# A change to a kernel

A Trainium2 kernel in Tile. Each change is traced through the code before it is run; then its result is given, and at the end why.

## The inputs

From the reference program:

~~~python
kernel_name = 'mk_adaln_ffn_d1_seqx_r4_1ecc4f'
~~~

The reference program's inputs, by name, type and shape:

~~~text
x: float32 [8, 256, 1024]
itok_B_2_6: int32 [8]
L0_cond_W_gate: float32 [2752, 1024]
L0_cond_W_up: float32 [2752, 1024]
L0_cond_W_down: float32 [1024, 2752]
L0_cond_A_gate: float32 [1, 16, 16, 1024]
L0_cond_B_gate: float32 [1, 16, 2752, 16]
L0_cond_A_up: float32 [1, 16, 16, 1024]
L0_cond_B_up: float32 [1, 16, 2752, 16]
L0_cond_A_down: float32 [1, 16, 16, 2752]
L0_cond_B_down: float32 [1, 16, 1024, 16]
L0_ffn_W_gate: float32 [1024, 8]
L0_ffn_b_gate: float32 [8]
L0_ffn_W_e: float32 [8, 1024, 1024]
L0_ffn_b_e: float32 [8, 1024]
~~~

## The kernel

This version passes the check below. Parts that the changes do not touch are left out, as marked.

~~~python
from contextlib import ExitStack
import concourse.bass as bass
import concourse.tile as tile
from concourse import mybir
from concourse.masks import make_identity
from concourse._compat import with_exitstack
F32 = mybir.dt.float32
I32 = mybir.dt.int32
BF16 = mybir.dt.bfloat16
AF = mybir.ActivationFunctionType
ALU = mybir.AluOpType
AX = mybir.AxisListType
P = 128
PSUM = bass.MemoryType.PSUM
B, S, H, F = 8, 256, 1024, 2752
R, RANK = 16, 16
E, TOP_K = 8, 2
T = B * S
KC = H // P
TH = T // 2
NB = 512
NTH = TH // P
FC = F // P
TAIL = FC
TW = F - FC * P
GROUPS = [[FC - 1, TAIL]] + [list(range(c, c + 4)) for c in range(0, FC - 1, 4)]
GW = [sum(TW if c == TAIL else P for c in g) for g in GROUPS]
C_OFF, C_MASK = 0, 2
C_TAIL = C_MASK + 2
C_TRI = C_TAIL + 4
C_IOTA = C_TRI + E * E
C_TOK = C_IOTA + P
C_THR = C_TOK + TOP_K * T // P
C_ROW = C_THR + T // P
C_ALL = C_ROW + 2
NT = (TOP_K * T + E * (P - 1)) // P
NTP = NT + 1
NSURE = TOP_K * T // P + E // 2
WROW = KC * NB + NB
NSLOT = 3
SKIP = 1 << 20
@with_exitstack
def tile_lora_glu_then_moe(ctx: ExitStack, tc: tile.TileContext, a: dict, out: bass.AP):
    nc = tc.nc
    const = ctx.enter_context(tc.tile_pool(name="const", bufs=1))
    dramp = ctx.enter_context(tc.tile_pool(name="rows", bufs=1, space=bass.MemoryType.DRAM))
    c0 = ctx.enter_context(ExitStack())
    xp = c0.enter_context(tc.tile_pool(name="x", bufs=1))
    wp = c0.enter_context(tc.tile_pool(name="w", bufs=2))
    actp = c0.enter_context(tc.tile_pool(name="act", bufs=2))
    condp = c0.enter_context(tc.tile_pool(name="cond", bufs=1))
    up = c0.enter_context(tc.tile_pool(name="u", bufs=2))
    lp = c0.enter_context(tc.tile_pool(name="lora", bufs=1))
    psp = ctx.enter_context(tc.tile_pool(name="ps", bufs=8, space=PSUM))
    def psum(name):
        return psp.tile([P, NB], F32, tag="ps", name=name)
    add, sub = ALU.add, ALU.subtract
    def vop(dst, x, y, op):
        nc.vector.tensor_tensor(dst, x, y, op)
    def pop(dst, x, y, op):
        nc.gpsimd.tensor_tensor(dst, x, y, op)
    xt = {}
    def load_x(h, eng, blocks):
        for kh, q in blocks:
            xt[h, kh, q] = xp.tile([P, KC // 2, NB], F32, tag=f"x{kh}{q}", name=f"x{h}_{kh}{q}")
            eng.dma_start(
                xt[h, kh, q].rearrange("p k t -> p (k t)"), a["xq"][h * 4 + kh * 2 + q]
            )
    def sums_x(h):
        t1, t2, t3 = (
            xp.tile([P, KC // 2, NB], F32, tag=f"xt{i}", name=f"xt{h}_{i}") for i in (1, 2, 3)
        )
        b11, b12, b21, b22 = (xt[h, kh, q] for kh, q in ((0, 0), (0, 1), (1, 0), (1, 1)))
        vop(t1, b12, b11, sub)
        vop(t2, b22, t1, sub)
        vop(t3, b22, b12, sub)
        xt[h, "ops"] = (b11, b21, b22, t1, t2, t3)
        return b12, b21, t2
    def last_sum_x(h, s):
        b12, b21, t2 = s
        vop(b12, b21, t2, sub)
        xt[h, "ops"] += (b12,)
    gu_w, d_w = {}, {}
    def sums_w(kind, raw, n, name):
        a11, a12, a22, a21 = (raw[:, i, :n] for i in range(4))
        s2, s3, s4 = (
            wp.tile([P, 2 * P if kind == "d" else NB], F32, tag=f"{kind}s{i}", name=f"{name}_s{i}", bufs=1)[:, :n]
            for i in (2, 3, 4)
        )
        pop(s3, a11, a21, sub)
        pop(a21, a21, a22, add)
        pop(s2, a21, a11, sub)
        pop(s4, a12, s2, sub)
        return a11, a12, a22, a21, s2, s3, s4
    def load_gu(h, c):
        raw = wp.tile([P, 4, NB], F32, tag="gu", name=f"wgu{h}_{c}")
        if c == TAIL:
            nc.sync.dma_start(
                raw.rearrange("p i n -> p (i n)")[:, : KC * P], a["W_tail"]
            )
            gu_w[h, c] = raw
            return
        nc.sync.dma_start(raw.rearrange("p i n -> p (i n)"), a["W_gu"][c])
        gu_w[h, c] = sums_w("gu", raw, NB, f"wgu{h}_{c}")
    def load_d(h, g, i):
        n = len(GROUPS[g]) // 2 * P
        raw = wp.tile([P, 4, 2 * P], F32, tag="d", name=f"wd{h}_{g}_{i}")
        nc.sync.dma_start(
            raw.rearrange("p i n -> p (i n)")[:, : 4 * n], a[f"W_d{g}"][i]
        )
        raw = raw.rearrange("p i n -> p (i n)")[:, : 4 * n].rearrange("p (i n) -> p i n", n=n)
        d_w[h, g, i] = sums_w("d", raw, n, f"wd{h}_{g}_{i}")
    idx = const.tile([P, 2], I32, name="idx")
    nc.scalar.dma_start(idx, a["idx"])
    ctab = const.tile([P, C_ALL], F32, name="ctab")
# ... lines 116 to 119 left out
    utri = const.tile([P, P], F32, name="utri")
    nc.scalar.dma_start(utri, a["utri"])
    comb = const.tile([P, P], F32, name="comb")
    nc.scalar.dma_start(comb, a["comb"])
    wgate = const.tile([P, KC, 32], F32, name="wgate")
    nc.scalar.dma_start(wgate.rearrange("p k e -> p (k e)"), a["W_router"])
    bgate = const.tile([P, E], F32, name="bgate")
    nc.scalar.dma_start(bgate, a["b_router"].partition_broadcast(P))
    ident = const.tile([P, P], F32, name="ident")
    make_identity(nc, ident)
    ones = const.tile([P, P], F32, name="ones")
    nc.vector.memset(ones, 1.0)
    cond_rows = dramp.tile([T, H], F32, name="cond_rows")
    idf = const.tile([P, 2], F32, name="idf")
    wrap = const.tile([P, 2], F32, name="wrap")
# ... lines 135 to 138 left out
    rowf = const.tile([P, 2, 2], F32, name="rowf")
    rowi = const.tile([P, 2, 2], I32, name="rowi")
# ... lines 141 to 145 left out
    rows = {(m, h): rowi[:, i, h : h + 1] for i, m in enumerate(("gu", "d")) for h in range(2)}
    def gather(dst, table, row):
        return nc.gpsimd.indirect_dma_start(
            out=dst,
            out_offset=None,
            in_=table,
            in_offset=bass.IndirectOffsetOnAxis(ap=row, axis=0),
        )
    def masked(dst, src):
        nc.vector.tensor_tensor(
            dst.rearrange("p (b s) -> p b s", s=S),
            src.rearrange("p (b s) -> p b s", s=S),
            ctab[:, C_MASK : C_MASK + 2].unsqueeze(2).to_broadcast([P, 2, S]),
            ALU.mult,
        )
    lora = {}
    def load_lora_gu(h):
        lora[h, "raw"] = lp.tile([P, H], F32, tag="raw", name=f"raw_gu{h}")
        gather(lora[h, "raw"], a["A_gu"], rows["gu", h])
    def load_lora_d(h):
        lora[h, "bd"] = lp.tile([P, H], F32, tag="bd", name=f"bd{h}")
        gather(lora[h, "bd"], a["B_d"], rows["d", h])
    def load_lora_group(h, g):
        w = GW[g]
        t = lp.tile([P, NB], F32, tag="bgu", name=f"bgu{h}_{g}", bufs=2)[:, :w]
        gather(t, a[f"B_gu{g}"], rows["gu", h])
        lora[h, "bgu", g] = t
        t = lp.tile([P, NB], F32, tag="ad", name=f"ad{h}_{g}")[:, :w]
        gather(t, a[f"A_d{g}"], rows["d", h])
        lora[h, "ad", g] = t
    def lora_aT(h):
        raw = lora[h, "raw"]
        aT = lora[h, "aT"] = lp.tile([P, KC, P], F32, tag="aT", name=f"aT{h}")
        for k0 in range(0, KC, 4):
            ps = psum(f"ps_aT{h}_{k0}")
            for k in range(4):
                nc.tensor.transpose(
                    ps[:, k * P : (k + 1) * P], raw[:, (k0 + k) * P : (k0 + k + 1) * P], ident
                )
            nc.scalar.copy(aT[:, k0 : k0 + 4, :].rearrange("p k r -> p (k r)"), ps)
    def lora_t(h):
        aT = lora[h, "aT"]
        ps = psum(f"ps_t{h}")
# ... lines 189 to 198 left out
        lora[h, "t"] = lp.tile([P, NB], F32, tag="t", name=f"t{h}")
        masked(lora[h, "t"], ps)
    def lora_rows(banks, w, t):
        for q in range(4):
            strip = slice(32 * q, 32 * q + 32)
            nc.tensor.matmul(
                banks[q],
                w[q][strip, :],
                t[strip, :],
                start=False,
                stop=True,
                skip_group_check=True,
            )
    def products(name, A, X, n, between=None):
        def prod(label, ai, xi, bank=None, stop=True):
            ps = psum(f"ps_{name}{label}") if bank is None else bank
            for j in range(n):
                nc.tensor.matmul(
                    ps,
                    A(ai, j),
                    X(xi, j),
                    start=(j == 0 and bank is None),
                    stop=(j == n - 1 and stop),
                    skip_group_check=True,
                )
            return ps
        p1 = prod("1", 0, 0, stop=False)
        u2 = up.tile([P, NB], F32, tag="u2", name=f"u2_{name}")
        nc.scalar.copy(u2, p1)
        p5 = prod("5", 3, 3, stop=False)
        if between is not None:
            between()
        p6 = prod("6", 4, 4)
        vop(u2, p6, u2, add)
        p7 = prod("7", 5, 5)
        u3 = up.tile([P, NB], F32, tag="u3", name=f"u3_{name}")
        vop(u3, p7, u2, add)
        vop(u2, p5, u2, add)
        prod("2", 1, 1, bank=p1, stop=False)
        p4 = prod("4", 2, 6, stop=False)
        p3 = prod("3", 6, 2, stop=False)
        return p1, p3, p4, p5, u3, u2
    acts = {}
    def act_tile(h, c, q):
        acts[h, c, q] = actp.tile([P, NB], F32, tag=f"a{q}", name=f"a{h}_{c}_{q}", bufs=6)
        return acts[h, c, q]
    def gate(sg, g):
        nc.scalar.activation(sg, g, AF.Sigmoid)
        vop(sg, g, sg, ALU.mult)
    def gate_up(h, g, c, between=None):
        bgu = lora[h, "bgu", g]
        at = GROUPS[g].index(c) * P
# ... lines 251 to 253 left out
        A, X = gu_w.pop((h, c)), xt[h, "ops"]
        X = lambda i, j: xt[h, "ops"][i][:, j, :]
# ... lines 256 to 259 left out
        for q, (lo, hi) in enumerate((((None, p1), (p4, u3)), ((p3, u4), (p5, u3)))):
            sg = up.tile([P, NB], F32, tag=f"sg{q}", name=f"sg{h}_{c}_{q}")
            if q == 0:
                gate(sg, p1)
                c21 = up.tile([P, NB], F32, tag="c21", name=f"c21_{h}_{c}", bufs=1)
# ... lines 265 to 271 left out
    def gate_up_tail(h, g, bgu):
        w = gu_w.pop((h, TAIL)).rearrange("p i n -> p (i n)")
        for q in range(2):
            b = lp.tile([P, 2, TW], F32, tag="btail", name=f"btail{h}_{q}")
# ... lines 276 to 290 left out
            sg = up.tile([P, NB], F32, tag=f"sg{q}", name=f"sgt{h}_{q}")
            gate(sg[:TW], ps[:TW])
            u = up.tile([P, NB], F32, tag="u3", name=f"ut{h}_{q}")
# ... lines 294 to 298 left out
    def act_sums(h, g, j):
        n = len(GROUPS[g]) // 2
        ca, cb = GROUPS[g][j], GROUPS[g][j + n]
        b11, b12, b21, b22 = acts[h, ca, 0], acts[h, ca, 1], acts[h, cb, 0], acts[h, cb, 1]
        t1, t2, t3, t4 = (
            actp.tile([P, NB], F32, tag=f"at{i}", name=f"at{h}_{g}_{j}_{i}") for i in range(4)
        )
        vop(t1, b12, b11, sub)
        vop(t2, b22, t1, sub)
        vop(t3, b22, b12, sub)
        vop(t4, b21, t2, sub)
        sums_a[h, g, j] = (b11, b21, b22, t1, t2, t3, t4)
    def lora_adT(h, g):
        raw, chunks = lora[h, "ad", g], GROUPS[g]
        aT = lora[h, "adT", g] = lp.tile([P, 4, 64], F32, tag="adT", name=f"adT{h}_{g}")
        ps = psum(f"ps_adT{h}_{g}").rearrange("p (j r) -> p j r", r=P)
        full = len(chunks) - (chunks[-1] == TAIL)
        for j, c in enumerate(chunks):
            w = TW if c == TAIL else P
            nc.tensor.transpose(ps[:w, j, :], raw[:, j * P : j * P + w], ident)
        nc.scalar.copy(aT[:, :full, :], ps[:, :full, :64])
        if full < len(chunks):
            nc.gpsimd.memset(aT[TW:, full, :], 0.0)
            nc.scalar.copy(aT[:TW, full, :], ps[:TW, full, :64])
    def lora_td(h, g):
        chunks, aT = GROUPS[g], lora[h, "adT", g]
        ps = psum(f"ps_td{h}_{g}")
# ... lines 326 to 336 left out
        if g == 0:
            lora[h, "td"] = lp.tile([P, NB], F32, tag="td", name=f"td{h}")
# ... lines 339 to 341 left out
    def lora_td_all(h):
        ps = psum(f"ps_tds{h}")
        nc.tensor.matmul(ps, comb, lora[h, "td"], start=True, stop=True)
        masked(lora[h, "td"], ps)
    cond = {}
    def down(h, g, i, between=None):
        n, last = len(GROUPS[g]) // 2, g == len(GROUPS) - 1
        A = d_w.pop((h, g, i))
# ... lines 350 to 356 left out
        if g == 0:
            for o in range(2):
                for q in range(2):
                    cond[h, 2 * i + o, q] = condp.tile(
# ... lines 361 to 376 left out
        for d, ps in ((d12, p3), (d21, p4), (d22, p5)):
            vop(d, ps, d, add)
    sel = const.tile([P, 2 * NTH, E], F32, name="sel")
    def router_part(h, i):
        ps = psum(f"ps_route{h}_{i}")
        for q in range(4):
            c = 2 * i + q // 2
            nc.tensor.matmul(
                ps[32 * q : 32 * q + 32, :], wgate[:, c, :], cond[h, c, q % 2], start=True, stop=True
            )
        if i == 0:
            lora[h, "lgT"] = up.tile([P, NB], F32, tag="c21", name=f"lgT{h}", bufs=1)
            nc.vector.tensor_copy(lora[h, "lgT"], ps)
        else:
            vop(lora[h, "lgT"], ps, lora[h, "lgT"], add)
    def router(h):
        ps = psum(f"ps_logit{h}")
# ... lines 394 to 397 left out
        parts = ps.rearrange("p (c m q e) -> p q c m e", m=2, q=2, e=32)
        lg = const.tile([P, 2, 4, E], F32, tag="lg", name=f"lg{h}")
# ... lines 400 to 410 left out
        beats, ties = (
            up.tile([P, NB], F32, tag=tag, name=f"{tag}cmp{h}").rearrange(
# ... lines 413 to 421 left out
        rank = const.tile([P, NTH, E], F32, tag="rank", name=f"rank{h}")
# ... lines 423 to 426 left out
    def rows_part(h, i):
        for t in range(0, NTH, 2):
# ... lines 429 to 436 left out
            row = up.tile([P, 2, 2 * P], F32, tag=f"sg{t // 2 % 2}", name=f"row{h}_{i}_{t}")
# ... lines 438 to 446 left out
    NG, NI = len(GROUPS), KC // 2
    x_sums = {}
    for h in range(2):
        done = set()
        def group_loads(g):
            if g < NG and (h, "bgu", g) not in lora:
                load_lora_group(h, g)
        def one_gate_up(g, c, between=None):
            if c in done or c == TAIL:
                return
            done.add(c)
            if (h, c) not in gu_w:
                load_gu(h, c)
            gate_up(h, g, c, between)
        def begin():
            if h == 0:
                lora_aT(h)
            lora_t(h)
            load_gu(h, TAIL)
            gate_up_tail(h, 0, lora[h, "bgu", 0][:, P : P + TW])
            last_sum_x(h, x_sums[h])
            if h == 1:
                finish(0)
        def finish(h):
            router_part(h, NI - 1)
            router(h)
            rows_part(h, NI - 1)
        for g, chunks in enumerate(GROUPS):
            group_loads(g)
            if g == 0:
# ... lines 477 to 491 left out
            if h == 0 and g == 1:
                written = [
                    tc.keep_in_program_order(nc.gpsimd.dma_start(o, x))
                    for o, x in ((out[:T, :], a["x"]), (out[T:, :], a["x"][:P, :]))
                ]
                load_lora_gu(1)
            if h == 0 and last:
                load_x(1, nc.gpsimd, ((0, 0), (0, 1), (1, 1), (1, 0)))
            for i in range(NI):
                load_d(h, g, i)
                def between():
                    if i == 0:
                        lora_td_all(h)
                    else:
                        router_part(h, i - 1)
                        rows_part(h, i - 1)
                down(h, g, i, between if last else None)
                if h == 0 and last and i == 1:
                    lora_aT(1)
# ... lines 511 to 514 left out
                load_lora_d(1)
    finish(1)
    c0.close()
    rp = ctx.enter_context(tc.tile_pool(name="routing", bufs=1))
    NTT = T // P
    NK = TOP_K * NTT
    def rt(shape, name, dt=F32):
        return rp.tile(shape, dt, name=name)
    sel2 = sel.rearrange("p t e -> p (t e)")
    ps = psum("ps_within")
    nc.tensor.matmul(ps[:, :P], utri, sel2, start=True, stop=True)
    within = ps[:, :P].rearrange("p (t e) -> p t e", e=E)
    ps = psum("ps_total")
    nc.tensor.matmul(ps[:, :P], ones, sel2, start=True, stop=True)
    total = ps[:, :P].rearrange("p (t e) -> p t e", e=E)
    scan = [rt([P, 2 * NTT, E], f"scan{i}") for i in range(2)]
# ... lines 531 to 545 left out
    nc.vector.tensor_tensor(
        over,
        count.unsqueeze(2).to_broadcast([P, E, NTT]),
        ctab[:, C_THR : C_THR + NTT].unsqueeze(1).to_broadcast([P, E, NTT]),
        ALU.is_gt,
    )
    ntile = rt([P, E], "ntile")
    nc.vector.tensor_reduce(ntile, over, AX.X, ALU.add)
    before = rt([P, E, E], "before")
    nc.vector.tensor_tensor(
        before,
        ntile.unsqueeze(1).to_broadcast([P, E, E]),
        ctab[:, C_TRI:C_IOTA].rearrange("p (e j) -> p e j", j=E),
        ALU.mult,
    )
    base = rt([P, E], "base")
    nc.vector.tensor_reduce(base, before, AX.X, ALU.add)
    ends = rt([P, E], "ends")
    nc.vector.tensor_tensor(ends, base, ntile, ALU.add)
    ntiles = rt([P, 1], "ntiles", I32)
    nc.vector.tensor_copy(ntiles, ends[:, E - 1 : E])
    endrow = rt([P, E], "endrow")
    nc.vector.scalar_tensor_tensor(endrow, base, float(P), count, ALU.mult, ALU.add)
    pos = rt([P, NTT, E], "pos")
    nc.vector.tensor_tensor(pos, within, incl, ALU.add)
    nc.vector.tensor_tensor(pos, pos, total, ALU.subtract)
    base128 = rt([P, E], "base128")
    nc.vector.tensor_scalar(base128, base, float(P), None, ALU.mult)
    nc.vector.tensor_tensor(
        pos, pos, base128.unsqueeze(1).to_broadcast([P, NTT, E]), ALU.add
    )
    nc.vector.tensor_tensor(pos, pos, sel, ALU.mult)
    slot = rt([P, TOP_K, NTT], "slot")
    both = rt([P, NTT], "both")
    nc.vector.tensor_reduce(slot[:, 1, :], pos, AX.X, ALU.max)
    nc.vector.tensor_reduce(both, pos, AX.X, ALU.add)
    nc.vector.tensor_tensor(slot[:, 0, :], both, slot[:, 1, :], ALU.subtract)
    sloti = rt([P, NK], "sloti", I32)
    tilei = rt([P, NK], "tilei", I32)
    tilef = rt([P, NK], "tilef")
    lane = rt([P, NK], "lane")
    slot2 = slot.rearrange("p k t -> p (k t)")
    nc.vector.tensor_copy(sloti, slot2)
    nc.vector.tensor_scalar(tilei, sloti, 7, None, ALU.arith_shift_right)
    nc.vector.tensor_copy(tilef, tilei)
    nc.vector.scalar_tensor_tensor(lane, tilef, -float(P), slot2, ALU.mult, ALU.add)
    lane1 = rt([P, NK, P], "lane1", BF16)
    tile1 = rt([P, NK, NTP], "tile1", BF16)
    tok1 = rt([P, NK, 2, NTP], "tok1", BF16)
    nc.vector.tensor_tensor(
        tile1,
        tilef.unsqueeze(2).to_broadcast([P, NK, NTP]),
        ctab[:, C_IOTA : C_IOTA + NTP].unsqueeze(1).to_broadcast([P, NK, NTP]),
        ALU.is_equal,
    )
    nc.vector.tensor_scalar(
        tok1[:, :, 0, :], tile1, ctab[:, C_ROW : C_ROW + 1], None, ALU.mult
    )
    nc.gpsimd.tensor_tensor(
        tok1[:, :, 1, :],
        tile1,
        ctab[:, C_TOK : C_TOK + NK].unsqueeze(2).to_broadcast([P, NK, NTP]),
        ALU.mult,
    )
    ps = psum("ps_token")
    for c in range(0, NK, 8):
        nc.vector.tensor_tensor(
            lane1[:, c : c + 8, :],
            lane[:, c : c + 8].unsqueeze(2).to_broadcast([P, 8, P]),
            ctab[:, C_IOTA : C_IOTA + P].unsqueeze(1).to_broadcast([P, 8, P]),
            ALU.is_equal,
        )
        for j in range(c, c + 8):
            nc.tensor.matmul(
                ps[:, : 2 * NTP],
                lane1[:, j, :],
                tok1[:, j, :, :].rearrange("p i t -> p (i t)"),
                start=(j == 0),
                stop=(j == NK - 1),
            )
    token = rt([P, NTP], "token")
    nc.vector.tensor_copy(token, ps[:, :NTP])
    nc.vector.scalar_tensor_tensor(
        token, ps[:, NTP : 2 * NTP], float(P), token, ALU.mult, ALU.add
    )
    nc.vector.tensor_scalar(token, token, float(P), -1.0, ALU.subtract, ALU.max)
    tokf = rt([P, NTP], "tokf")
    nc.vector.tensor_scalar(tokf, token, 0.0, None, ALU.max)
    gidx = rt([P, NTP], "gidx", I32)
    nc.vector.tensor_copy(gidx, tokf)
    empty = rt([P, NTP], "empty")
    nc.vector.tensor_scalar(
        empty, token, 0.0, ctab[:, C_ROW + 1 : C_ROW + 2], ALU.is_lt, ALU.mult
    )
    nc.vector.tensor_tensor(empty, token, empty, ALU.add)
    sidx = rt([P, NTP], "sidx", I32)
    nc.vector.tensor_copy(sidx, empty)
    begun = rt([P, NTP, E], "begun")
    nc.vector.tensor_tensor(
        begun,
        ctab[:, C_IOTA : C_IOTA + NTP].unsqueeze(2).to_broadcast([P, NTP, E]),
        base.unsqueeze(1).to_broadcast([P, NTP, E]),
        ALU.is_ge,
    )
    left = rt([P, NTP, E], "left")
    nc.vector.scalar_tensor_tensor(
        left,
        ctab[:, C_IOTA : C_IOTA + NTP].unsqueeze(2).to_broadcast([P, NTP, E]),
        -float(P),
        endrow.unsqueeze(1).to_broadcast([P, NTP, E]),
        ALU.mult,
        ALU.add,
    )
    nc.vector.tensor_tensor(left, left, begun, ALU.mult)
    nrowf = rt([P, NTP], "nrowf")
    nc.vector.tensor_reduce(nrowf, left, AX.X, ALU.max)
    nc.vector.tensor_scalar(nrowf, nrowf, 0.0, float(P), ALU.max, ALU.min)
    nrow = rt([P, NTP], "nrow", I32)
    nc.vector.tensor_copy(nrow, nrowf)
    past = rt([P, NTP, E - 1], "past")
    nc.vector.tensor_tensor(
        past,
        ctab[:, C_IOTA : C_IOTA + NTP].unsqueeze(2).to_broadcast([P, NTP, E - 1]),
        ends[:, : E - 1].unsqueeze(1).to_broadcast([P, NTP, E - 1]),
        ALU.is_ge,
    )
    expert = rt([P, NTP], "expert")
    nc.vector.tensor_reduce(expert, past, AX.X, ALU.add)
    wrow = rt([P, NTP], "wrow")
    nc.vector.tensor_scalar(
        wrow, expert, float(P), ctab[:, C_ROW : C_ROW + 1], ALU.mult, ALU.add
    )
    held = rt([P, NTP], "held")
    nc.vector.tensor_tensor(
        held[:, NSLOT:], expert[:, NSLOT:], expert[:, :-NSLOT], ALU.is_equal
    )
    nc.vector.scalar_tensor_tensor(
        wrow[:, NSLOT:], held[:, NSLOT:], float(SKIP), wrow[:, NSLOT:], ALU.mult, ALU.add
    )
    widx = rt([P, NTP], "widx", I32)
    nc.vector.tensor_copy(widx, wrow)
    wep = ctx.enter_context(tc.tile_pool(name="we", bufs=1))
    gp = ctx.enter_context(tc.tile_pool(name="gathered", bufs=3))
    wslot = [
        [wep.tile([P, WROW], F32, name=f"we{i}_{nh}") for nh in range(2)] for i in range(NSLOT)
    ]
    def indirect(dst, src, col, **kw):
        return nc.gpsimd.indirect_dma_start(
            out=dst,
            out_offset=None,
            in_=src,
            in_offset=bass.IndirectOffsetOnAxis(ap=col, axis=0),
            **kw,
        )
    gathered = {}
    issued = []
    def load_rows(i):
        gathered[i] = gp.tile([P, H], F32, tag="g", name=f"g{i}")
        issued.append(indirect(gathered[i], cond_rows, gidx[:, i : i + 1]))
    def load_w(i):
        for nh in range(2):
            issued.append(
                indirect(
                    wslot[i % NSLOT][nh],
                    a[f"W_e{nh}"],
                    widx[:, i : i + 1],
                    bounds_check=E * P - 1,
                    oob_is_err=False,
                )
            )
    def transposed(i):
        g = gathered.pop(i)
        gT = gp.tile([P, KC, P], F32, tag="gT", name=f"gT{i}")
        for k0 in range(0, KC, 4):
            ps = psum(f"ps_g{i}_{k0}")
            for k in range(4):
                nc.tensor.transpose(
                    ps[:, k * P : (k + 1) * P], g[:, (k0 + k) * P : (k0 + k + 1) * P], ident
                )
            nc.scalar.copy(gT[:, k0 : k0 + 4, :].rearrange("p k t -> p (k t)"), ps)
        return gT
    def products(i, gT, parts):
        w, n, cols = wslot[i % NSLOT], P // parts, H // max(parts, 2)
        y = gp.tile([P, H], F32, tag="y", name=f"y{i}_{parts}")
        for half in range(2 if parts == 1 else 1):
            strips = [(half, slice(0, P))] if parts == 1 else [
                (j, slice(j * n, (j + 1) * n)) for j in range(parts)
            ]
            ps = psum(f"ps_e{i}_{parts}_{half}")
            for k in range(KC):
                for j, lanes in strips:
                    nh, c = divmod(j * cols, NB)
                    nc.tensor.matmul(
                        ps[lanes, :cols],
                        gT[:, k, :n],
                        w[nh][:, k * NB + c : k * NB + c + cols],
                        start=(k == 0),
                        stop=(k == KC - 1),
                    )
            z = gp.tile([P, NB], F32, tag="z", name=f"z{i}_{parts}_{half}")
            for j, lanes in strips:
                nh, c = divmod(j * cols, NB)
                nc.vector.tensor_tensor(
                    z[lanes, :cols],
                    ps[lanes, :cols],
                    w[nh][lanes, KC * NB + c : KC * NB + c + cols],
                    ALU.add,
                )
                nc.scalar.activation(
                    y[:n, j * cols : (j + 1) * cols], z[lanes, :cols], AF.Relu, scale=1.0 / TOP_K
                )
        added = nc.gpsimd.indirect_dma_start(
            out=out,
            out_offset=bass.IndirectOffsetOnAxis(ap=sidx[:n, i : i + 1], axis=0),
            in_=y[:n],
            in_offset=None,
            compute_op=ALU.add,
        )
        for w in written:
            tc.add_manual_dep(
                added.ins,
                w.ins.name,
                mybir.DependencyInfo(mybir.DependencyClass.Sync, mybir.DependencyReason.DATA),
                reason="the output's rows",
            )
        for ins in issued:
            tc.add_manual_dep(
                added.ins,
                ins.ins.name,
                mybir.DependencyInfo(mybir.DependencyClass.NoSync, mybir.DependencyReason.DATA),
                reason="loads go first",
            )
        return added
    def one_tile(i, gT):
        if i == 0:
            return [products(i, gT, 1)]
        n = nc.values_load(
            nrow[:1, i : i + 1], skip_runtime_bounds_check_because="clamped on VectorE"
        )
        done = []
        with tc.If(n > P // 2) as full:
            done.append(products(i, gT, 1))
        with full.Else():
            with tc.If(n > P // 4) as half:
                done.append(products(i, gT, 2))
            with half.Else():
                done.append(products(i, gT, 4))
        return done
    tiles = nc.values_load(ntiles[:1, :1], min_val=TOP_K * T // P, max_val=NT)
    AHEAD = 3
    for i in range(AHEAD):
        load_rows(i)
        if i < NSLOT - 1:
            load_w(i)
    gT = {i: transposed(i) for i in range(2)}
    with ExitStack() as nested:
        for i in range(NT):
            if i >= NSURE:
                nested.enter_context(tc.If(tiles > i))
            if i + AHEAD < NT:
                load_rows(i + AHEAD)
            if i + NSLOT - 1 < NT:
                load_w(i + NSLOT - 1)
            written = one_tile(i, gT.pop(i))
            issued.clear()
            if i + 2 < NT:
                gT[i + 2] = transposed(i + 2)
def kernel(
    x, itok_B_2_6,
    L0_cond_W_gate, L0_cond_W_up, L0_cond_W_down,
    L0_cond_A_gate, L0_cond_B_gate, L0_cond_A_up, L0_cond_B_up, L0_cond_A_down, L0_cond_B_down,
    L0_ffn_W_gate, L0_ffn_b_gate, L0_ffn_W_e, L0_ffn_b_e,
):
    import numpy as np
    import concourse.bacc as bacc
    from concourse.bass_utils import run_bass_kernel_spmd
    def rows_of_A(m):
        return np.asarray(m)[0].reshape(R * RANK, -1)
    def rows_of_B(m):
        return np.asarray(m)[0].transpose(0, 2, 1).reshape(R * RANK, -1)
    p = np.arange(P)
    strip = p // 32
    ctab = np.zeros((P, C_ALL), np.float32)
    ctab[:, C_OFF] = p % RANK + (strip >= 2) * (R * RANK)
    ctab[:, C_OFF + 1] = p % RANK
    ctab[:, C_MASK : C_MASK + 2] = 0.5 * ((p // RANK)[:, None] % 2 == np.arange(2))
    ctab[:, C_TAIL : C_TAIL + 4] = strip[:, None] == np.arange(4)
    ctab[:, C_TRI:C_IOTA] = (np.arange(E)[None, :] < np.arange(E)[:, None]).reshape(-1)
    ctab[:, C_IOTA:C_TOK] = p
    ctab[:, C_TOK:C_THR] = np.tile(np.arange(T // P) + 1, TOP_K)
    ctab[:, C_THR:C_ROW] = np.arange(T // P) * P
    ctab[:, C_ROW] = p
    ctab[:, C_ROW + 1] = T + 1 + p
    batch = (strip % 2) * 2 + (p // RANK) % 2
    batch = np.stack([batch, batch + 4], axis=1)
    def blocks(m, rows, cols):
        m = m[rows]
        return m.reshape(-1, P, m.shape[1])[:, :, cols].transpose(1, 0, 2).reshape(P, -1)
    xf = np.asarray(x).reshape(T, H)
    xT = xf.T
    A_gu = np.concatenate([rows_of_A(L0_cond_A_gate), rows_of_A(L0_cond_A_up)])
    B_gu = np.concatenate([rows_of_B(L0_cond_B_gate), rows_of_B(L0_cond_B_up)])
    A_d = rows_of_A(L0_cond_A_down)
    WgT, WuT = np.asarray(L0_cond_W_gate).T, np.asarray(L0_cond_W_up).T
    WdT = np.concatenate(
        [np.asarray(L0_cond_W_down).T, np.zeros(((FC + 1) * P - F, H), np.float32)]
    )
    router = np.zeros((H, 32), np.float32)
    router[:, :E] = np.asarray(L0_ffn_W_gate)
    K0, K1 = slice(0, H // 2), slice(H // 2, H)
    ins = {
        "ctab": ctab,
        "idx": np.asarray(itok_B_2_6)[batch],
        "x": xf,
        "xq": np.stack(
            [
                blocks(xT, k, slice(t0, t0 + NB))
                for h in range(2)
                for k in (K0, K1)
# ... lines 865 to 869 left out
        "W_gu": np.stack(
            [
                np.concatenate(
                    [
                        blocks(w, k, slice(c * P, (c + 1) * P))
                        for w, k in ((WgT, K0), (WgT, K1), (WuT, K1), (WuT, K0))
                    ],
                    axis=1,
                )
                for c in range(FC)
            ]
        ),
        "W_tail": blocks(
            np.concatenate([WgT[:, FC * P :], WuT[:, FC * P :]], axis=1), slice(0, H), slice(0, P)
        ),
        "W_router": blocks(router, slice(0, H), slice(0, 32)),
        "b_router": np.asarray(L0_ffn_b_gate),
        "comb": (p[:, None] % 64 == p[None, :] % 64).astype(np.float32),
        "utri": (p[:, None] < p[None, :]).astype(np.float32),
    }
    for nh in range(2):
        hs = slice(nh * NB, (nh + 1) * NB)
        w = np.asarray(L0_ffn_W_e)[:, :, hs].reshape(E, KC, P, NB).transpose(0, 2, 1, 3)
        b = np.broadcast_to(np.asarray(L0_ffn_b_e)[:, None, hs], (E, P, NB))
        ins[f"W_e{nh}"] = np.concatenate([w.reshape(E, P, KC * NB), b], axis=2).reshape(E * P, WROW)
    for g, chunks in enumerate(GROUPS):
        f = np.concatenate([np.arange(c * P, min((c + 1) * P, F)) for c in chunks])
        ins[f"B_gu{g}"] = B_gu[:, f]
        ins[f"A_d{g}"] = A_d[:, f]
        n = len(chunks) // 2
        fa, fb = (
            np.concatenate([np.arange(c * P, (c + 1) * P) for c in cs])
            for cs in (chunks[:n], chunks[n:])
        )
        ins[f"W_d{g}"] = np.stack(
            [
                np.concatenate(
                    [
                        blocks(WdT, f, slice((2 * i + o) * P, (2 * i + o + 1) * P))
                        for o, f in ((0, fa), (0, fb), (1, fb), (1, fa))
                    ],
                    axis=1,
                )
                for i in range(KC // 2)
            ]
        )
    nc = bacc.Bacc("TRN2", target_bir_lowering=False, num_devices=1)
    arrays, aps = {}, {}
    for name, v in ins.items():
        v = np.ascontiguousarray(v)
        arrays[f"in_{name}"] = v
        aps[name] = nc.dram_tensor(
            f"in_{name}", v.shape, mybir.dt.from_np(v.dtype), kind="ExternalInput"
        ).ap()
    out = nc.dram_tensor("out", (T + P, H), F32, kind="ExternalOutput").ap()
    with tile.TileContext(nc) as tc:
        tile_lora_glu_then_moe(tc, aps, out)
    r = run_bass_kernel_spmd(nc, [arrays], core_ids=[0])
    return r.results[0]["out"][:T].reshape(B, S, H)
~~~

## The check

Each version is built for the chip and then run in the instruction-level simulator with its race detector on. The run must end, and the outputs must be finite and agree with the reference within bounds. A version can fail by a data race, a semaphore race, a deadlock, NaN or inf, wrong values, a read of memory that it has not written, or a refusal by the build. The simulator fills memory that was never written with NaN and refuses most reads of bytes that still belong to an earlier tile. Tile gives a tile its slot at its first write; tiles of one tag take their slots in the order in which the code first writes them, while other ready work may be reordered; a deadlock over slots is found when the kernel is built.

## Change 1, to the kernel above

~~~diff
--- before.py
+++ after.py
@@ -36,9 +36,8 @@
 NT = (TOP_K * T + E * (P - 1)) // P
 NTP = NT + 1
 NSURE = TOP_K * T // P + E // 2
-WROW = KC * NB + NB
-NSLOT = 3
-SKIP = 1 << 20
+WB = KC // 2 * NB
+WROW = 4 * WB + H
 @with_exitstack
 def tile_lora_glu_then_moe(ctx: ExitStack, tc: tile.TileContext, a: dict, out: bass.AP):
     nc = tc.nc
@@ -515,11 +514,28 @@
                 load_lora_d(1)
     finish(1)
     c0.close()
-    rp = ctx.enter_context(tc.tile_pool(name="routing", bufs=1))
+    tabp = ctx.enter_context(tc.tile_pool(name="tables", bufs=1))
+    gp = ctx.enter_context(tc.tile_pool(name="gathered", bufs=3))
+    wep = ctx.enter_context(tc.tile_pool(name="we0", bufs=1))
+    raw = [wep.tile([P, WROW], F32, name="we0")]
+    c1 = ctx.enter_context(ExitStack())
+    rp = c1.enter_context(tc.tile_pool(name="routing", bufs=1))
     NTT = T // P
     NK = TOP_K * NTT
-    def rt(shape, name, dt=F32):
-        return rp.tile(shape, dt, name=name)
+    def rt(shape, name, dt=F32, pool=rp):
+        return pool.tile(shape, dt, name=name)
+    def indirect(dst, src, col, **kw):
+        return nc.gpsimd.indirect_dma_start(
+            out=dst,
+            out_offset=None,
+            in_=src,
+            in_offset=bass.IndirectOffsetOnAxis(ap=col, axis=0),
+            **kw,
+        )
+    def load_w(which, col):
+        return indirect(
+            raw[which], a["W_e"], col, bounds_check=E * P - 1, oob_is_err=False
+        )
     sel2 = sel.rearrange("p t e -> p (t e)")
     ps = psum("ps_within")
     nc.tensor.matmul(ps[:, :P], utri, sel2, start=True, stop=True)
@@ -562,10 +578,26 @@
     nc.vector.tensor_reduce(base, before, AX.X, ALU.add)
     ends = rt([P, E], "ends")
     nc.vector.tensor_tensor(ends, base, ntile, ALU.add)
-    ntiles = rt([P, 1], "ntiles", I32)
+    ntiles = rt([P, 1], "ntiles", I32, tabp)
     nc.vector.tensor_copy(ntiles, ends[:, E - 1 : E])
     endrow = rt([P, E], "endrow")
     nc.vector.scalar_tensor_tensor(endrow, base, float(P), count, ALU.mult, ALU.add)
+    past = rt([P, NTP, E], "past")
+    nc.vector.tensor_tensor(
+        past,
+        ctab[:, C_IOTA : C_IOTA + NTP].unsqueeze(2).to_broadcast([P, NTP, E]),
+        ends.unsqueeze(1).to_broadcast([P, NTP, E]),
+        ALU.is_ge,
+    )
+    expert = rt([P, NTP], "expert")
+    nc.vector.tensor_reduce(expert, past, AX.X, ALU.add)
+    firstf = rt([P, 1], "firstf")
+    nc.vector.tensor_scalar(
+        firstf, expert[:, :1], float(P), ctab[:, C_ROW : C_ROW + 1], ALU.mult, ALU.add
+    )
+    firstw = rt([P, 1], "firstw", I32, tabp)
+    nc.vector.tensor_copy(firstw, firstf)
+    load_w(0, firstw)
     pos = rt([P, NTT, E], "pos")
     nc.vector.tensor_tensor(pos, within, incl, ALU.add)
     nc.vector.tensor_tensor(pos, pos, total, ALU.subtract)
@@ -631,14 +663,14 @@
     nc.vector.tensor_scalar(token, token, float(P), -1.0, ALU.subtract, ALU.max)
     tokf = rt([P, NTP], "tokf")
     nc.vector.tensor_scalar(tokf, token, 0.0, None, ALU.max)
-    gidx = rt([P, NTP], "gidx", I32)
+    gidx = rt([P, NTP], "gidx", I32, tabp)
     nc.vector.tensor_copy(gidx, tokf)
     empty = rt([P, NTP], "empty")
     nc.vector.tensor_scalar(
         empty, token, 0.0, ctab[:, C_ROW + 1 : C_ROW + 2], ALU.is_lt, ALU.mult
     )
     nc.vector.tensor_tensor(empty, token, empty, ALU.add)
-    sidx = rt([P, NTP], "sidx", I32)
+    sidx = rt([P, NTP], "sidx", I32, tabp)
     nc.vector.tensor_copy(sidx, empty)
     begun = rt([P, NTP, E], "begun")
     nc.vector.tensor_tensor(
@@ -660,59 +692,79 @@
     nrowf = rt([P, NTP], "nrowf")
     nc.vector.tensor_reduce(nrowf, left, AX.X, ALU.max)
     nc.vector.tensor_scalar(nrowf, nrowf, 0.0, float(P), ALU.max, ALU.min)
-    nrow = rt([P, NTP], "nrow", I32)
+    nrow = rt([P, NTP], "nrow", I32, tabp)
     nc.vector.tensor_copy(nrow, nrowf)
-    past = rt([P, NTP, E - 1], "past")
+    flagf = rt([P, NTP], "flagf")
+    nc.vector.memset(flagf, 1.0)
+    nc.vector.tensor_tensor(flagf[:, 1:], expert[:, 1:], expert[:, :-1], ALU.not_equal)
+    flag = rt([P, NTP], "flag", I32, tabp)
+    lastf = rt([P, NTP], "lastf")
+    nc.vector.memset(lastf, 0.0)
+    nc.vector.scalar_tensor_tensor(
+        lastf[:, :-1], flagf[:, 1:], 2.0, flagf[:, :-1], ALU.mult, ALU.add
+    )
+    nc.vector.tensor_copy(flag, lastf)
+    used = rt([P, E], "used")
+    nc.vector.tensor_scalar(used, ntile, 0.0, 1.0, ALU.is_gt, ALU.mult)
+    turns = rt([P, NTP, E], "turns")
     nc.vector.tensor_tensor(
+        turns, past, used.unsqueeze(1).to_broadcast([P, NTP, E]), ALU.mult
+    )
+    turnf = rt([P, NTP], "turnf")
+    nc.vector.tensor_reduce(turnf, turns, AX.X, ALU.add)
+    turn = rt([P, NTP], "turn", I32, tabp)
+    nc.vector.tensor_copy(turn, turnf)
+    nc.vector.tensor_scalar(turn, turn, 1, None, ALU.bitwise_and)
+    stop = rt([P, NTP, E], "stop")
+    nc.vector.scalar_tensor_tensor(
+        stop,
         past,
-        ctab[:, C_IOTA : C_IOTA + NTP].unsqueeze(2).to_broadcast([P, NTP, E - 1]),
-        ends[:, : E - 1].unsqueeze(1).to_broadcast([P, NTP, E - 1]),
+        float(2 * NTP),
+        ends.unsqueeze(1).to_broadcast([P, NTP, E]),
+        ALU.mult,
+        ALU.add,
+    )
+    behind = rt([P, NTP], "behind")
+    nc.vector.tensor_reduce(behind, stop, AX.X, ALU.min)
+    nc.vector.tensor_tensor(
+        stop,
+        behind.unsqueeze(2).to_broadcast([P, NTP, E]),
+        ends.unsqueeze(1).to_broadcast([P, NTP, E]),
         ALU.is_ge,
     )
-    expert = rt([P, NTP], "expert")
-    nc.vector.tensor_reduce(expert, past, AX.X, ALU.add)
-    wrow = rt([P, NTP], "wrow")
+    nextf = rt([P, NTP], "nextf")
+    nc.vector.tensor_reduce(nextf, stop, AX.X, ALU.add)
     nc.vector.tensor_scalar(
-        wrow, expert, float(P), ctab[:, C_ROW : C_ROW + 1], ALU.mult, ALU.add
-    )
-    held = rt([P, NTP], "held")
-    nc.vector.tensor_tensor(
-        held[:, NSLOT:], expert[:, NSLOT:], expert[:, :-NSLOT], ALU.is_equal
-    )
-    nc.vector.scalar_tensor_tensor(
-        wrow[:, NSLOT:], held[:, NSLOT:], float(SKIP), wrow[:, NSLOT:], ALU.mult, ALU.add
-    )
-    widx = rt([P, NTP], "widx", I32)
-    nc.vector.tensor_copy(widx, wrow)
-    wep = ctx.enter_context(tc.tile_pool(name="we", bufs=1))
-    gp = ctx.enter_context(tc.tile_pool(name="gathered", bufs=3))
-    wslot = [
-        [wep.tile([P, WROW], F32, name=f"we{i}_{nh}") for nh in range(2)] for i in range(NSLOT)
-    ]
-    def indirect(dst, src, col, **kw):
-        return nc.gpsimd.indirect_dma_start(
-            out=dst,
-            out_offset=None,
-            in_=src,
-            in_offset=bass.IndirectOffsetOnAxis(ap=col, axis=0),
-            **kw,
-        )
+        nextf, nextf, float(P), ctab[:, C_ROW : C_ROW + 1], ALU.mult, ALU.add
+    )
+    nextw = rt([P, NTP], "nextw", I32, tabp)
+    nc.vector.tensor_copy(nextw, nextf)
+    c1.close()
+    wep = ctx.enter_context(tc.tile_pool(name="we1", bufs=1))
+    raw.append(wep.tile([P, WROW], F32, name="we1"))
+    wsum = [wep.tile([P, 4, WB], F32, name=f"ws{i}") for i in range(2)]
+    bias = [wep.tile([P, NB], F32, name=f"bias{i}") for i in range(2)]
+    HALF = P // 2
+    lo, hi = slice(0, HALF), slice(HALF, P)
+    def block(which, kh, nh):
+        at = (2 * nh + kh) * WB
+        return raw[which][:, at : at + WB]
+    def sums_w(which):
+        b11, b12, b21, b22 = (block(which, kh, nh) for kh in range(2) for nh in range(2))
+        t1, t2, t3, t4 = (wsum[which][:, i, :] for i in range(4))
+        vop(t1, b12, b11, sub)
+        vop(t2, b22, t1, sub)
+        vop(t3, b22, b12, sub)
+        vop(t4, b21, t2, sub)
+        b0, b1 = (raw[which][:, 4 * WB + nh * NB : 4 * WB + (nh + 1) * NB] for nh in range(2))
+        nc.vector.tensor_copy(bias[which][lo], b0[lo])
+        vop(bias[which][hi], b0[hi], b1[hi], sub)
+    PLAIN = (0, *range(NSURE + 2, NT))
     gathered = {}
     issued = []
     def load_rows(i):
         gathered[i] = gp.tile([P, H], F32, tag="g", name=f"g{i}")
         issued.append(indirect(gathered[i], cond_rows, gidx[:, i : i + 1]))
-    def load_w(i):
-        for nh in range(2):
-            issued.append(
-                indirect(
-                    wslot[i % NSLOT][nh],
-                    a[f"W_e{nh}"],
-                    widx[:, i : i + 1],
-                    bounds_check=E * P - 1,
-                    oob_is_err=False,
-                )
-            )
     def transposed(i):
         g = gathered.pop(i)
         gT = gp.tile([P, KC, P], F32, tag="gT", name=f"gT{i}")
@@ -723,37 +775,87 @@
                     ps[:, k * P : (k + 1) * P], g[:, (k0 + k) * P : (k0 + k + 1) * P], ident
                 )
             nc.scalar.copy(gT[:, k0 : k0 + 4, :].rearrange("p k t -> p (k t)"), ps)
-        return gT
-    def products(i, gT, parts):
-        w, n, cols = wslot[i % NSLOT], P // parts, H // max(parts, 2)
-        y = gp.tile([P, H], F32, tag="y", name=f"y{i}_{parts}")
+        if i in PLAIN:
+            return gT, None
+        a11, a12, a21, a22 = (
+            gT[:, kh * 4 : kh * 4 + 4, rows] for rows in (lo, hi) for kh in range(2)
+        )
+        st = gp.tile([P, 4, KC // 2, HALF], F32, tag="s", name=f"s{i}", bufs=2)
+        s1, s2, s3, s4 = (st[:, i] for i in range(4))
+        vop(s1, a21, a22, add)
+        vop(s2, s1, a11, sub)
+        vop(s3, a11, a21, sub)
+        vop(s4, a12, s2, sub)
+        return gT, (a11, a12, a22, s1, s2, s3, s4)
+    def relu(dst, src):
+        nc.scalar.activation(dst, src, AF.Relu, scale=1.0 / TOP_K)
+    def plain(i, gT, which, parts):
+        n, cols = P // parts, H // max(parts, 2)
+        y = gp.tile([P, H], F32, tag="y", name=f"y{i}_{which}_{parts}", bufs=2)
         for half in range(2 if parts == 1 else 1):
             strips = [(half, slice(0, P))] if parts == 1 else [
                 (j, slice(j * n, (j + 1) * n)) for j in range(parts)
             ]
-            ps = psum(f"ps_e{i}_{parts}_{half}")
+            ps = psum(f"ps_e{i}_{which}_{parts}_{half}")
             for k in range(KC):
                 for j, lanes in strips:
                     nh, c = divmod(j * cols, NB)
+                    c += k % 4 * NB
                     nc.tensor.matmul(
                         ps[lanes, :cols],
                         gT[:, k, :n],
-                        w[nh][:, k * NB + c : k * NB + c + cols],
+                        block(which, k // 4, nh)[:, c : c + cols],
                         start=(k == 0),
                         stop=(k == KC - 1),
                     )
-            z = gp.tile([P, NB], F32, tag="z", name=f"z{i}_{parts}_{half}")
+            z = gp.tile([P, NB], F32, tag="z", name=f"z{i}_{which}_{parts}_{half}", bufs=2)
             for j, lanes in strips:
-                nh, c = divmod(j * cols, NB)
-                nc.vector.tensor_tensor(
-                    z[lanes, :cols],
-                    ps[lanes, :cols],
-                    w[nh][lanes, KC * NB + c : KC * NB + c + cols],
-                    ALU.add,
+                at = 4 * WB + j * cols
+                vop(z[lanes, :cols], ps[lanes, :cols], raw[which][lanes, at : at + cols], add)
+                relu(y[:n, j * cols : (j + 1) * cols], z[lanes, :cols])
+        return y
+    def strassen(i, A, which):
+        a11, a12, a22, s1, s2, s3, s4 = A
+        b11, b12, b21, b22 = (block(which, kh, nh) for kh in range(2) for nh in range(2))
+        t1, t2, t3, t4 = (wsum[which][:, i, :] for i in range(4))
+        px, py, pz, pw = (psum(f"ps_{n}{i}_{which}") for n in "xyzw")
+        one = [(px[lo], a11, b11, k, k == 0, True) for k in range(4)]
+        one += [(py[lo], s4, b22, k, k == 0, k == 3) for k in range(4)]
+        one += [(pz[lo], s3, t3, k, k == 0, k == 1) for k in (0, 1)]
+        one += [(px[lo], a12, b21, k, False, k == 3) for k in range(4)]
+        two = [(py[hi], s1, t1, k, k == 0, k == 3) for k in range(4)]
+        two += [(pz[hi], s2, t2, k, k == 0, k == 3) for k in range(4)]
+        two += [(pw[hi], s3, t3, k, k == 2, k == 3) for k in (2, 3)]
+        two += [(px[hi], a22, t4, k, k == 0, k == 3) for k in range(4)]
+        u = gp.tile([P, NB], F32, tag="u", name=f"u{i}_{which}", bufs=2)
+        v = gp.tile([P, NB], F32, tag="v", name=f"v{i}_{which}", bufs=2)
+        y = gp.tile([P, H], F32, tag="y", name=f"y{i}_{which}", bufs=2)
+        b1 = raw[which][:, 4 * WB + NB :]
+        for n, pair in enumerate(zip(one, two)):
+            for dst, w, x, k, start, stop in pair:
+                nc.tensor.matmul(
+                    dst,
+                    w[:, k, :],
+                    x[:, k * NB : (k + 1) * NB],
+                    start=start,
+                    stop=stop,
+                    skip_group_check=True,
                 )
-                nc.scalar.activation(
-                    y[:n, j * cols : (j + 1) * cols], z[lanes, :cols], AF.Relu, scale=1.0 / TOP_K
-                )
+            if n == 3:
+                vop(u[lo], px[lo], b1[lo], add)
+        vop(u[lo], pz[hi], u[lo], add)
+        vop(v[lo], py[hi], u[lo], add)
+        vop(u[lo], pz[lo], u[lo], add)
+        vop(v[hi], pw[hi], u[lo], add)
+        z1 = gp.tile([P, NB], F32, tag="z", name=f"z{i}_{which}_1", bufs=2)
+        vop(z1, py, v, add)
+        relu(y[:, NB:], z1)
+        z0 = gp.tile([P, NB], F32, tag="z", name=f"z{i}_{which}_0", bufs=2)
+        vop(z0, px, bias[which], add)
+        vop(z0[hi], z0[hi], v[hi], add)
+        relu(y[:, :NB], z0)
+        return y
+    def add_rows(i, y, n):
         added = nc.gpsimd.indirect_dma_start(
             out=out,
             out_offset=bass.IndirectOffsetOnAxis(ap=sidx[:n, i : i + 1], axis=0),
@@ -776,40 +878,61 @@
                 reason="loads go first",
             )
         return added
-    def one_tile(i, gT):
+    def value(table, i):
+        return nc.values_load(
+            table[:1, i : i + 1], skip_runtime_bounds_check_because="worked out on VectorE"
+        )
+    def either(cond, body):
+        with tc.If(cond < 1) as first:
+            body(0)
+        with first.Else():
+            body(1)
+    def weights(i):
+        which, f = value(turn, i), value(flag, i)
+        with tc.If(f > 0):
+            with tc.If(f != 2):
+                either(which, lambda w: load_w(1 - w, nextw[:, i : i + 1]))
+            with tc.If(f > 1):
+                either(which, lambda w: sums_w(1 - w))
+        return which
+    def one_tile(i, gT, A):
         if i == 0:
-            return [products(i, gT, 1)]
-        n = nc.values_load(
-            nrow[:1, i : i + 1], skip_runtime_bounds_check_because="clamped on VectorE"
-        )
+            return [add_rows(0, plain(0, gT, 0, 1), P)]
+        which, n = weights(i), value(nrow, i)
         done = []
         with tc.If(n > P // 2) as full:
-            done.append(products(i, gT, 1))
+            either(
+                which,
+                lambda w: done.append(
+                    add_rows(i, strassen(i, A, w) if A else plain(i, gT, w, 1), P)
+                ),
+            )
         with full.Else():
             with tc.If(n > P // 4) as half:
-                done.append(products(i, gT, 2))
+                either(which, lambda w: done.append(add_rows(i, plain(i, gT, w, 2), P // 2)))
             with half.Else():
-                done.append(products(i, gT, 4))
+                either(which, lambda w: done.append(add_rows(i, plain(i, gT, w, 4), P // 4)))
         return done
     tiles = nc.values_load(ntiles[:1, :1], min_val=TOP_K * T // P, max_val=NT)
     AHEAD = 3
     for i in range(AHEAD):
         load_rows(i)
-        if i < NSLOT - 1:
-            load_w(i)
-    gT = {i: transposed(i) for i in range(2)}
+    load_w(1, nextw[:, :1])
+    ready = {0: transposed(0)}
+    sums_w(0)
+    ready[1] = transposed(1)
+    with tc.If(value(flag, 0) > 1):
+        sums_w(1)
     with ExitStack() as nested:
         for i in range(NT):
             if i >= NSURE:
                 nested.enter_context(tc.If(tiles > i))
             if i + AHEAD < NT:
                 load_rows(i + AHEAD)
-            if i + NSLOT - 1 < NT:
-                load_w(i + NSLOT - 1)
-            written = one_tile(i, gT.pop(i))
+            written = one_tile(i, *ready.pop(i))
             issued.clear()
             if i + 2 < NT:
-                gT[i + 2] = transposed(i + 2)
+                ready[i + 2] = transposed(i + 2)
 def kernel(
     x, itok_B_2_6,
     L0_cond_W_gate, L0_cond_W_up, L0_cond_W_down,
@@ -887,11 +1010,9 @@
         "comb": (p[:, None] % 64 == p[None, :] % 64).astype(np.float32),
         "utri": (p[:, None] < p[None, :]).astype(np.float32),
     }
-    for nh in range(2):
-        hs = slice(nh * NB, (nh + 1) * NB)
-        w = np.asarray(L0_ffn_W_e)[:, :, hs].reshape(E, KC, P, NB).transpose(0, 2, 1, 3)
-        b = np.broadcast_to(np.asarray(L0_ffn_b_e)[:, None, hs], (E, P, NB))
-        ins[f"W_e{nh}"] = np.concatenate([w.reshape(E, P, KC * NB), b], axis=2).reshape(E * P, WROW)
+    w = np.asarray(L0_ffn_W_e).reshape(E, 2, KC // 2, P, 2, NB).transpose(0, 3, 4, 1, 2, 5)
+    b = np.broadcast_to(np.asarray(L0_ffn_b_e)[:, None, :], (E, P, H))
+    ins["W_e"] = np.concatenate([w.reshape(E, P, 4 * WB), b], axis=2).reshape(E * P, WROW)
     for g, chunks in enumerate(GROUPS):
         f = np.concatenate([np.arange(c * P, min((c + 1) * P, F)) for c in chunks])
         ins[f"B_gu{g}"] = B_gu[:, f]
~~~

### Trace

1. Hunks in order.
- Constants: `WB` = 4·512 = 2048, `WROW` = 4·2048+1024 = 9216. `NSLOT` and `SKIP` go.
- Pools: `tables`, `gathered` and `we0` open before `routing`, which now sits in `c1`. `load_w` moves up.
- Routing: `past` widens to E columns and moves up with `expert`; `firstw` and an early `load_w(0, firstw)` are added.
- Index tables move to `tabp`; `flag`, `turn` and `nextw` are new; `wrow`, `held` and `widx` go.
- `c1.close()`; pool `we1` holds `raw[1]`, `wsum` and `bias`. `sums_w` is redefined.
- `transposed` adds tag `s`; `products` becomes `plain` and `strassen` (four PSUM tiles, tags `u`, `v`).
- `weights`, `either` and `one_tile` choose buffers with runtime Ifs.
- Host: one `W_e` replaces two.

2. Space, with `c0` and `c1` closed. NT = 5112//128 = 39, NTP = 40.
- `raw` 2·36864 = 73728; `wsum` 2·32768 = 65536; `bias` 4096. Sum 143360.
- `gathered`: g 12288, gT 12288, s 8192, y 8192, z 4096, u 4096, v 4096 = 53248.
- Tables about 1.1 KB; const about 5.6 KB (ctab 1000, wgate 1024, five of 512, small ones).
- Total is near 203.4 KB against about 212,800 bytes, so some 9 KB remain. While routing runs, `we1` does not exist yet and the total is lower.

3. Names. Does the second `sums_w` break `load_gu` and `load_d`, which call the first by closure? All those calls run before `c0.close()`, ahead of the redefinition. The same holds for the first `products`. `raw` is local in the earlier functions, and `i` in the generators does not leak into `strassen`.

4. Host layout. `reshape(E, 2, KC // 2, P, 2, NB).transpose(0, 3, 4, 1, 2, 5)` gives (E, P, nh, kh, k, n). `at = (2 * nh + kh) * WB` matches. The bias follows at 8192, read as `4 * WB + nh * NB`. A gathered row is 36864 bytes, and rows number 1024, matching `bounds_check=E * P - 1`.

5. Tables, tried with tile counts 5, 0, 6, …, giving ends 5, 5, 11.
- Tile 0: `past` is all 0, so `expert` 0 and `turn` 0; `firstw` names expert 0. `behind` = 5; ends ≤ 5 number 2, so `nextw` names expert 2, correctly skipping the empty one.
- Tile 5: expert 2; `turns` counts only used experts, so `turn` = 1. That matches `load_w(1, nextw[:, :1])`.
- A leading empty expert has end 0 and `used` 0: `turn[0]` stays 0.
- `flag`: 1 on a first tile, 2 on a last, 3 on both. Tile 0 gets `flagf` 1 from the memset. Column 38 uses `flagf[39]`; column 39 is zero and never read by the loop.
- Past the last tile `expert` is 8, so the last real tile is flagged 2. For the last expert, `nextw` is 1024+p, out of bounds and skipped.

6. Does a skipped load leave `sums_w(1 - w)` reading unwritten bytes? At the last expert's final tile it reads `raw[1-w]`. Two experts per token means at least two used experts, so the unconditional load into `raw[1]` is in range, and `raw[0]` was filled through `firstw`. The bytes read are an older expert's: finite, same tile, never used later.

7. Buffer life. First tile of an expert: `f != 2` loads the next weights into `1 - w`. Last tile: `f > 1` forms their sums. With f = 3 both happen in that order. Tile 0 is covered outside the loop by `load_w(1, …)`, `sums_w(0)` and the If on `value(flag, 0) > 1`. Every expert change thus has loaded and summed weights. Could the load overwrite a block in use? The previous expert's reads of `raw[1-w]` are earlier in the code, and Tile orders the write after them; the current tile reads `raw[w]`.

8. `wsum[1]` and `bias[1]` may first be written in an untaken If. Do later reads meet unwritten memory? A tile of turn 1 follows a tile flagged 2 or 3 of turn 0, whose `sums_w(1)` is taken: in the prologue for tile 0, otherwise in `weights`. `wsum` lies behind `raw[1]`'s 36864 bytes in the reused region, beyond the printed `routing` tiles (lane1 8192, tok1 5120, tile1 2560, five of 1280, smaller ones).

9. Algebra of `strassen`. A: `a11, a12, a21, a22` run over token half, then K half; B over kh, then nh. S1=A21+A22, S2=S1−A11, S3=A11−A21, S4=A12−S2; T1=B12−B11, T2=B22−T1, T3=B22−B12, t4=B21−T2.
- `u[lo]` = P1+b1, then +P6; `v[lo]` = P5+that; `u[lo]` gains S3·T3 over k 0,1; `v[hi]` adds k 2,3.
- `z1[lo]` = S4·B22+v = C12+b1; `z1[hi]` = P5+U3+b1 = C22+b1.
- `z0[lo]` = P1+P2+b0 = C11+b0. `z0[hi]` = A22·t4+(b0−b1)+U3+b1 = C21+b0. All four are right.

10. PSUM. Each list holds 14 entries: one 4+4+2+4, two 4+4+2+4. At pair 3 `px[lo]` holds P1, and DVE reads it. Pairs 4–9 write py, pz and pw; pair 10 resumes `px[lo]` with start False while `px[hi]` starts. Does that start clear the lower half's bits? The Trainium skill's PSUM page clears bank × quadrants written, and partitions 64–127 are quadrants 2–3. `pw` starts at `k == 2`; only `pw[hi]` is read. The px read and rewrite conflict is tracked by Tile per bank. First writes go px, py, pz, pw: four of eight slots.

11. Operand rules. `vop(u[lo], pz[hi], u[lo], add)` takes one PSUM and one SBUF input in different quadrants. The Trainium skill's Vector engine page concerns two SBUF inputs in different quadrants; `b0[hi]`, `b1[hi]` and `z0[hi]`, `v[hi]` agree. No instruction has two PSUM inputs, and GpSimd receives none. `bitwise_and` on `turn` is int32 with an integer immediate, the form of the `tilei` shift.

12. `plain`: parts 4, j = 3: `divmod(768, 512)` gives nh 1, c 256; k = 5 adds 512 in `block(which, 1, 1)`. Bias at 8192+768. Correct.

13. Slots. `s{i+2}` is written after tile i's branches; two are live, bufs 2. Tile 0 and tile 38 (`PLAIN`) make none, and `A` None selects `plain`. `g{i+3}` follows `transposed(i)`. `z` takes two per branch with two slots, z1 before z0. Tile 36's `s` is written outside the nested If and read inside it.

14. Output order: `done` collects up to six adds, and each next `added` gets a Sync dependency on all of them, so accumulations stay serial. `load_w` is no longer in `issued`, which carried only NoSync edges.

15. Forecast: nothing followed leads to a fault. Riskiest is the runtime-chosen buffer read in `strassen(i, A, w)`, closed by `either(which, lambda w: sums_w(1 - w))` on the preceding expert's last tile. What remains uncertain is the builder's handling of deeper Ifs and of `f != 2`. A pass is expected.

Verdict before the run: it passes the check (chance of passing: 74 in 100).

### Result

The version passed the check. It also gave the right result on a Trainium2 chip.

## Why change 1 passed

A near version deadlocked:

~~~text
DeadlockException: Deadlock detected!
Tile s38_17616 (needed by I-17619, InstTensorTensor from kernel.py::58) is waiting for a slot of tag 's' of pool 'gathered' (bufs=2); all of that tag's slots are held by s36_16989, s37_17304.
If the tiles on a line above must be live at the same time, raise bufs= for their tag or give some of them another tag.
  line 1044, in kernel: with tile.TileContext(nc) as tc:
~~~

From that version to this one:

~~~diff
--- before.py
+++ after.py
@@ -760,4 +760,5 @@
         nc.vector.tensor_copy(bias[which][lo], b0[lo])
         vop(bias[which][hi], b0[hi], b1[hi], sub)
+    PLAIN = (0, *range(NSURE + 2, NT))
     gathered = {}
     issued = []
@@ -775,5 +776,5 @@
                 )
             nc.scalar.copy(gT[:, k0 : k0 + 4, :].rearrange("p k t -> p (k t)"), ps)
-        if i == 0:
+        if i in PLAIN:
             return gT, None
         a11, a12, a21, a22 = (
@@ -900,10 +901,11 @@
         which, n = weights(i), value(nrow, i)
         done = []
-        def y_tile(body, n):
-            y = {}
-            either(which, lambda w: y.update({w: body(w)}))
-            return y
         with tc.If(n > P // 2) as full:
-            either(which, lambda w: done.append(add_rows(i, strassen(i, A, w), P)))
+            either(
+                which,
+                lambda w: done.append(
+                    add_rows(i, strassen(i, A, w) if A else plain(i, gT, w, 1), P)
+                ),
+            )
         with full.Else():
             with tc.If(n > P // 4) as half:
~~~

The tightest place is tag `s`, with `bufs=2`. `NSURE` is 32 + 4 = 36, so `PLAIN` is (0, 38). `transposed(36)` and `transposed(37)` run in trips 34 and 35, before any `nested.enter_context(tc.If(tiles > i))`. `transposed(38)` runs in trip 36, inside the first of those Ifs.

The near version skipped sums only for `if i == 0:`, so it wrote s38 there, and the build refused: s38 was waiting while s36 and s37 held both slots. Tile 37's sums are still needed. Tile 36's last reader is already behind in code order, yet its slot was not free. Likely a tile first written outside an If gives its slot back only after the If, because the If is scheduled as one unit; the message names the tiles and holders but not that reason.

Here `if i in PLAIN:` returns `gT, None` for 38, so no third `s` tile exists, and `strassen(i, A, w) if A else plain(i, gT, w, 1)` multiplies directly. gT38 finds the third slot of its tag; g38 is loaded in trip 35, outside the Ifs.

The trace in hindsight. Step 13 decided it by noting that tile 38 makes no `s` tile and that tile 36's `s` crosses into the If. It did not ask what a third `s` tile inside that If would do, and step 15 named the buffer choice as the riskiest access instead.

Step 13 is false in "`z` takes two per branch": `plain` with parts 2 or 4 runs one half and takes one `z`; parts 1 and `strassen` take two. Step 3's "The same holds for the first `products`" has no redefinition to point to: the change replaces the second `products` with `plain` and `strassen`, so nothing redefines the first.

The pass settles step 15's doubt about the deeper Ifs and `f != 2` building. The build accepted the space in step 2. The right result on the chip also supports the algebra of step 9 for the inputs run.

To carry over. When a rotating tile is first written before a runtime If and read inside it, count it as holding its slot through the If, and check that tiles of the same tag first written inside still find a free slot.
